# A change to a kernel

A Trainium2 kernel in raw Bass. Each change is traced through the code before it is run; then its result is given, and at the end why.

## The inputs

From the reference program:

~~~python
kernel_name = 'mk_adj_ffn_d4_adj_r2_8b2232'
~~~

The reference program's inputs, by name, type and shape:

~~~text
x: float32 [64, 128, 128]
adj: float32 [64, 128, 128]
L0_gnn_W_rel: float32 [128, 128]
L0_gnn_b_rel: float32 [128]
L0_gnn_W_root: float32 [128, 128]
L0_gnn_ln_gamma: float32 [128]
L0_gnn_ln_beta: float32 [128]
L0_ffn_U_i: float32 [128, 128]
L0_ffn_V_i: float32 [128, 128]
L0_ffn_b_i: float32 [128]
L0_ffn_U_f: float32 [128, 128]
L0_ffn_V_f: float32 [128, 128]
L0_ffn_b_f: float32 [128]
L0_ffn_U_c: float32 [128, 128]
L0_ffn_V_c: float32 [128, 128]
L0_ffn_b_c: float32 [128]
L0_ffn_U_o: float32 [128, 128]
L0_ffn_V_o: float32 [128, 128]
L0_ffn_b_o: float32 [128]
L1_gnn_weight: float32 [256, 128]
L1_gnn_bias: float32 [128]
L1_ffn_Wr: float32 [128, 8]
L1_ffn_br: float32 [8]
L1_ffn_W1: float32 [8, 128, 256]
L1_ffn_b1: float32 [8, 256]
L1_ffn_W2: float32 [8, 256, 128]
L1_ffn_b2: float32 [8, 128]
L1_ffn_gamma: float32 [128]
L1_ffn_beta: float32 [128]
L2_gnn_Wq: float32 [128, 128]
L2_gnn_Wk: float32 [128, 128]
L2_gnn_Wv: float32 [128, 128]
L2_gnn_Wo: float32 [128, 128]
L2_gnn_bo: float32 [128]
L2_ffn_Wr: float32 [128, 8]
L2_ffn_W1s: float32 [128, 512]
L2_ffn_b1s: float32 [512]
L2_ffn_W2s: float32 [512, 128]
L2_ffn_b2s: float32 [128]
L2_ffn_W1p: float32 [8, 128, 512]
L2_ffn_b1p: float32 [8, 512]
L2_ffn_W2p: float32 [8, 512, 128]
L2_ffn_b2p: float32 [8, 128]
L3_gnn_weight: float32 [128, 128]
L3_gnn_bias: float32 [128]
L3_ffn_router_w: float32 [32, 128]
L3_ffn_router_b: float32 [32]
L3_ffn_W1: float32 [32, 128, 32]
L3_ffn_b1: float32 [32, 32]
L3_ffn_W2: float32 [32, 32, 128]
L3_ffn_b2: float32 [32, 128]
~~~

## The kernel

This version passes the check below. Parts that the changes do not touch are left out, as marked.

~~~python
import concourse.bass as bass
from concourse import mybir
from contextlib import ExitStack
FP32 = mybir.dt.float32
INT32 = mybir.dt.int32
UINT32 = mybir.dt.uint32
ALU = mybir.AluOpType
ACT = mybir.ActivationFunctionType
AX = mybir.AxisListType
P = 128
B, T, H = 64, 128, 128
G = 4
NG = B // G
GW = G * T
# ... lines 15 to 26 left out
E3, F3 = 32, 32
# ... lines 28 to 47 left out
def in_turn(n, parts):
    depth = max(lag for lag, _ in parts)
    for j in range(n + depth):
        for lag, emit in parts:
            if 0 <= j - lag < n:
                emit(j - lag)
def unrolled(n, parts):
    in_turn(n, [(lag, lambda i, emit=emit: emit(i, i % 2, i // 2)) for lag, emit in parts])
def reused(eng, sem, i, lag, per=1):
    if isinstance(i, int) and i < lag:
        return
    eng.wait_ge(sem, (i - (lag - 1)) * per)
def program(nc, a, out):
    ctx = ExitStack()
    with ctx:
# ... lines 63 to 68 left out
        def lb(name, shape, dt=FP32):
            return layers[0].enter_context(nc.sbuf_tensor(name, shape, dt))
# ... lines 71 to 80 left out
        X = sb("X", [P, B * H])
# ... lines 82 to 86 left out
        PS = [BANKS[:, k, :] for k in range(8)]
        ident = sb("ident", [P, P])
        ones = sb("ones", [P, P])
# ... lines 90 to 94 left out
        MV = sb("MV", [P, 2, G, 2])
        RS = sb("RS", [P, 2, 5, G])
# ... lines 97 to 99 left out
        WA = sb("WA", [P, 2, GW])
# ... lines 101 to 104 left out
        WF = sb("WF", [P, 2, GW])
# ... lines 106 to 108 left out
        def cols(t, i, w=GW, at=0, n=None):
            n = w if n is None else n
            return t[:, i * w + at:i * w + at + n] if isinstance(i, int) else t[:, bass.ds(i * w + at, n)]
        def tile(t, k):
            return t[:, k * T:(k + 1) * T]
# ... lines 114 to 121 left out
        def wait_apart(eng, sem, value):
            value = value if isinstance(value, int) else eng.to_reg(value)
            eng.wait_ge(setup.const, 1)
            eng.wait_ge(sem, value)
# ... lines 126 to 138 left out
        def normalise(v, i, par, dst, mv, rs, row, s_done):
            for k in range(G):
                last = v.tensor_scalar(tile(dst[:, par], k), cols(X, i, GW, k * H, H), mv[:, par, k, 0:1],
                                       rs[:, par, row, k:k + 1], ALU.subtract, ALU.mult)
            last.then_inc(s_done, 1)
# ... lines 144 to 175 left out
        with nc.Block() as block:
# ... lines 177 to 185 left out
            def _(v):
                def stats(i, par, half):
                    wait_apart(v, (s.in0, s.in1)[par], 32 * half + 32)
                    statistics(v, i, par, STATS, MV, s.raw, s.mv)
                def norm(i, par, half):
                    v.wait_ge(s.r2, i + 1)
                    reused(v, s.h_ps, i, 2)
                    normalise(v, i, par, WA, MV, RS, 4, s.xn)
                    normalise(v, i, par, WC, MV, RS, 1, s.t4)
                    v.wait_ge(s.t4, i + 1)
                    v.tensor_tensor(cols(X, i), cols(X, i), WC[:, par], ALU.add).then_inc(s.x1, 1)
                def add(i, par, half):
                    v.wait_ge(s.back, i + 1)
                    v.wait_ge(s.x1, i + 1)
                    v.tensor_tensor(cols(X, i), cols(X, i), PS[4], ALU.add).then_inc(s.x2, 1)
                    wait_apart(v, s.x2, i + 1)
                    statistics(v, i, par, STATSB, MVB, s.raw2, s.mv2)
                def norm2(i, par, half):
# ... lines 204 to 208 left out
            def _(pool):
                def dev(i, par, half):
                    inverse_deviation(pool, i, par, MV, RS, s.mv, s.var, s.rstd)
                    pool.wait_ge(s.rstd, i + 1)
                    pool.tensor_tensor(RS[:, par, 2, :], MV[:, par, :, 1], RS[:, par, 1, :], ALU.mult).then_inc(s.t1, 1)
                    pool.wait_ge(s.t1, i + 1)
                    pool.tensor_tensor(RS[:, par, 3, :], RS[:, par, 2, :], RS[:, par, 1, :], ALU.mult).then_inc(s.t2, 1)
                    pool.wait_ge(s.t2, i + 1)
                    pool.tensor_tensor(RS[:, par, 2, :], RS[:, par, 3, :], epsilon[:], ALU.add).then_inc(s.t3, 1)
                    pool.wait_ge(s.t3, i + 1)
                    pool.tensor_tensor(RS[:, par, 3, :], RS[:, par, 2, :], mhalf[:], ALU.pow).then_inc(s.t3b, 1)
                    pool.wait_ge(s.t3b, i + 1)
                    pool.tensor_tensor(RS[:, par, 4, :], RS[:, par, 3, :], RS[:, par, 1, :], ALU.mult).then_inc(s.r2, 1)
# ... lines 222 to 225 left out
            def _(pe):
# ... lines 227 to 230 left out
                def hT(i, par, half):
                    pe.wait_ge(s.xn, i + 1)
# ... lines 233 to 261 left out
            def _(act):
                def adjT(i, par, half):
                    act.wait_ge(s.adjT_ps, i + 1)
                    act.copy(cols(AT, i), PS[0]).then_inc(s.adjT, 1)
                def hT(i, par, half):
                    act.wait_ge(s.h_ps, i + 1)
                    reused(act, s.conv, i, 2)
                    act.activation(WB[:, par], PS[1], ACT.Identity, scale=W["g0"][:], bias=W["be0"][:]).then_inc(s.hT, 1)
# ... lines 270 to 272 left out
                def relu(i, par, half):
                    act.wait_ge(s.conv, i + 1)
                    reused(act, s.back, i, 2)
                    act.activation(WD[:, par], PS[3], ACT.Relu, bias=W["b0"][:]).then_inc(s.relu, 1)
                def xT(i, par, half):
                    act.wait_ge(s.x_ps, i + 1)
# ... lines 279 to 296 left out
        with nc.Block() as block:
# ... lines 298 to 308 left out
            def _(pe):
                half = STEPS * B // 2
                def inputs(j, par, gate_at, part):
                    gate = "ico"[gate_at]
                    pe.matmul(PS[2 * gate_at + par][:, part * half:(part + 1) * half], wr["U" + gate][:],
                              cols(FEAT, j, STEPS * B, part * half, half), start=(part == 0), stop=False,
                              skip_group_check=True)
                def turn(j, par, prefetch):
                    for u in range(STEPS):
                        step = j * STEPS + u
                        pe.wait_ge(s.h if step else s.zero, step if step else 2)
                        for gate_at, (gate, sem) in enumerate(zip("ico", (s.i, s.g, s.o))):
                            pe.matmul(PS[2 * gate_at + par][:, u * B:(u + 1) * B], wr["V" + gate][:],
                                      cols(HS, j, STEPS * B, u * B, B), start=False, stop=True,
                                      skip_group_check=True).then_inc(sem, 1)
# ... lines 324 to 334 left out
            def _(act):
                def turn(j, par):
                    for u in range(STEPS):
                        step, sp_ = j * STEPS + u, u % 2
                        for at, (gate, made, done, f) in enumerate((("i", s.i, s.it, ACT.Sigmoid), ("c", s.g, s.gt, ACT.Tanh),
                                                                    ("o", s.o, s.ot, ACT.Sigmoid))):
                            act.wait_ge(made, step + 1)
                            act.activation(gates[:, at, sp_, :], PS[2 * at + par][:, u * B:(u + 1) * B], f,
                                           bias=wr["b" + gate][:]).then_inc(done, 1)
# ... lines 344 to 371 left out
        s = sems("l1", "w in0 in1 sum inv inv2 adjn adjT_ps adjT h h_ps x1 raw mv var rstd xn x_ps xT xw_ps xw conv relu back x2 "
# ... lines 373 to 379 left out
        with nc.Block() as block:
# ... lines 381 to 391 left out
            def _(pool):
                def hidden(i, par, half):
                    reused(pool, s.h_ps, i, 2)
                    src = HS_v[:, G * i:G * i + G, :] if isinstance(i, int) else HS_v[:, bass.ds(i * G, G), :]
                    pool.tensor_copy(WF[:, par].rearrange("p (b t) -> p b t", b=G), src).then_inc(s.h, 1)
# ... lines 397 to 402 left out
            def _(v):
                def rows(i, par, half):
                    v.wait_ge((s.in0, s.in1)[par], 16 * half + 16)
                    v.reduce_sum(ROWS[:, par, 0, :], STAGE[:, par].rearrange("p (b j) -> p b j", b=G), AX.X).then_inc(s.sum, 1)
# ... lines 407 to 415 left out
                def add(i, par, half):
                    v.wait_ge(s.h_ps, i + 1)
                    v.tensor_tensor(cols(X, i), cols(X, i), PS[0], ALU.add).then_inc(s.x1, 1)
                    wait_apart(v, s.x1, i + 1)
                    statistics(v, i, par, STATS, MV, s.raw, s.mv)
                def norm(i, par, half):
                    v.wait_ge(s.rstd, i + 1)
                    reused(v, s.x_ps, i, 2)
                    normalise(v, i, par, WA, MV, RS, 1, s.xn)
                def add2(i, par, half):
                    v.wait_ge(s.back, i + 1)
                    v.tensor_tensor(cols(X, i), cols(X, i), PS[5], ALU.add).then_inc(s.x2, 1)
                    wait_apart(v, s.x2, i + 1)
                    statistics(v, i, par, STATSB, MVB, s.raw2, s.mv2)
                def norm2(i, par, half):
# ... lines 431 to 435 left out
            def _(pe):
# ... lines 437 to 444 left out
                def xT(i, par, half):
                    pe.wait_ge(s.xn, i + 1)
# ... lines 447 to 467 left out
                def feat(i, par, half):
# ... lines 469 to 474 left out
            def _(act):
# ... lines 476 to 479 left out
                def xT(i, par, half):
                    act.wait_ge(s.x_ps, i + 1)
# ... lines 482 to 487 left out
                def relu(i, par, half):
                    act.wait_ge(s.conv, i + 1)
                    reused(act, s.back, i, 2)
                    act.activation(WD[:, par], PS[4], ACT.Relu, bias=b1g[:]).then_inc(s.relu, 1)
                def feat(i, par, half):
# ... lines 493 to 496 left out
                    last.then_inc(s.feat, 1)
                act.wait_ge(s.w, 3 * 16)
                pipelined(act, NG, [(3, relu), (2, xT), (2, adjT), (2, xw), (4, feat)])
        s = sems("route", "w br lg m nm e sm rs rw ld l1 l2 scl sc m2 nm2 e2 sm2 rs2 rw2 top idx d ed den w1 w2 idf "
# ... lines 501 to 522 left out
        with nc.Block() as block:
            @block.sync
            def _(sp):
                sp.dma_start(wr1[:], a["L1_ffn_Wr"]).then_inc(s.w, 16)
                sp.dma_start(br1[:], a["L1_ffn_br"].partition_broadcast(B)).then_inc(s.w, 16)
# ... lines 528 to 530 left out
                sp.dma_start(gam[:], a["L1_ffn_gamma"].partition_broadcast(P)).then_inc(load_e1, 16)
                sp.dma_start(bet[:], a["L1_ffn_beta"].partition_broadcast(P)).then_inc(load_e1, 16)
# ... lines 533 to 537 left out
            def _(pe):
                pe.wait_ge(s.w, 4 * 16)
                pe.matmul(PS[0][0:B, 0:E1], XM[:], wr1[:], start=True, stop=True).then_inc(s.lg, 1)
                pe.wait_ge(s.rw, 1)
                pe.matmul(PS[1][0:B, 0:E1], ones[0:B, 0:B], R[:, 4, :], start=True, stop=True).then_inc(s.ld, 1)
# ... lines 543 to 554 left out
            def _(act):
                act.wait_ge(s.nm, 1)
                act.activation(R[:, 2, :], R[:, 0, :], ACT.Exp, bias=c1[:, 0:1], accum_out=c1[:, 1:2]).then_inc(s.e, 1)
                act.wait_ge(s.nm2, 1)
                act.activation(R[:, 8, :], R[:, 6, :], ACT.Exp, bias=c1[:, 2:3], accum_out=c1[:, 3:4]).then_inc(s.e2, 1)
# ... lines 560 to 562 left out
            def _(v):
                v.wait_ge(s.w, 4 * 16)
                v.wait_ge(s.lg, 1)
                v.scalar_tensor_tensor(R[:, 0, :], PS[0][0:B, 0:E1], 1.0 / T, br1[:], ALU.mult, ALU.add).then_inc(s.m, 1)
                v.wait_ge(s.m, 1)
                v.tensor_reduce(c1[:, 0:1], R[:, 0, :], AX.X, ALU.max, negate=True).then_inc(s.nm, 1)
# ... lines 569 to 581 left out
                v.tensor_reduce(c1[:, 2:3], R[:, 6, :], AX.X, ALU.max, negate=True).then_inc(s.nm2, 1)
# ... lines 583 to 587 left out
                v.max(R[:, 12, :], R[:, 10, :]).then_inc(s.top, 1)
                v.wait_ge(s.top, 1)
                v.max_index(IDXU[:], R[:, 12, :], R[:, 10, :]).then_inc(s.idx, 1)
                v.tensor_tensor(R[:, 11, 0:1], R[:, 12, 1:2], R[:, 12, 0:1], ALU.subtract).then_inc(s.d, 1)
                v.wait_ge(s.idx, 1)
                v.tensor_copy(IDXF[:], IDXU[:]).then_inc(s.idf, 1)
# ... lines 594 to 600 left out
                v.wait_ge(s.idf, 1)
                v.tensor_scalar(R[:, 15, :], iota8[0:B, :], IDXF[:, 0:1], R[:, 13, 0:1], ALU.is_equal, ALU.mult).then_inc(s.wd1, 1)
                v.tensor_scalar(R[:, 16, :], iota8[0:B, :], IDXF[:, 1:2], R[:, 13, 1:2], ALU.is_equal, ALU.mult).then_inc(s.wd2, 1)
# ... lines 604 to 616 left out
                v.tensor_scalar(ONEH1[:], PS[3][0:E1, 2 * B:4 * B], PIDX1[0:E1, 0:1], None, ALU.is_equal).then_inc(s.oneh, 1)
# ... lines 618 to 630 left out
        with nc.Block() as block:
# ... lines 632 to 641 left out
            def _(pool):
# ... lines 643 to 646 left out
                def beta(i):
                    if i % G == 0:
                        x = cols(X, i // G).rearrange("p (b h) -> p b h", b=G)
                        pool.tensor_tensor(x, x, bet[:].unsqueeze(1).to_broadcast([P, G, H]), ALU.add).then_inc(s.bet, 1)
# ... lines 651 to 683 left out
            def _(act):
                def gelu(i):
                    act.wait_ge(s.h_ps, i + 1)
                    reused(act, s.y_ps, i, 2)
                    for k in range(2):
                        for c in range(C1):
                            last = act.activation(tile(HB[:, i % 2], k * C1 + c), tile(PS[i % 2], k * C1 + c), ACT.Gelu,
                                                  bias=BT1[:, c, 2 * i + k:2 * i + k + 1])
                    last.then_inc(s.gelu, 1)
                def first(i):
                    act.wait_ge(s.y_ps, i + 1)
                    reused(act, s.z, i, 2)
                    act.activation(M1[:, i % 2, 0:H], tile(PS[2 + i % 2], 0), ACT.Copy, scale=WBC[:, 2 * i:2 * i + 1]).then_inc(s.m1, 1)
                in_turn(B, [(0, gelu), (1, first)])
            @block.vector
            def _(v):
# ... lines 700 to 704 left out
                def stats(i):
# ... lines 706 to 710 left out
                def norm(i):
                    v.scalar_tensor_tensor(D1[:, i % 2, 0:H], Z1[:, i % 4, :], MVB[:, i % 2, 0, 0:1], gam[:], ALU.subtract, ALU.mult
                                           ).then_inc(s.n, 1)
# ... lines 714 to 722 left out
        s = sems("l2a", "w zero raw mv var rstd xn x_ps xT keep v_ps v x1 scaled")
# ... lines 724 to 729 left out
        with nc.Block() as block:
            @block.sync
            def _(sp):
# ... lines 733 to 737 left out
                sp.dma_start(bo_b[:], a["L2_gnn_bo"].partition_broadcast(P)).then_inc(s.w, 16)
# ... lines 739 to 744 left out
            def _(pool):
# ... lines 746 to 750 left out
                def keep(i, par, half):
                    pool.wait_ge(s.xT, i + 1)
                    pool.tensor_copy(cols(FEAT, i), WB[:, par]).then_inc(s.keep, 1)
                    pool.wait_ge(s.xn, i + 1)
                    x = cols(X, i).rearrange("p (b h) -> p b h", b=G)
                    pool.tensor_tensor(x, x, bo_b[:].unsqueeze(1).to_broadcast([P, G, H]), ALU.add).then_inc(s.x1, 1)
# ... lines 757 to 759 left out
            def _(v):
                def stats(i, par, half):
                    statistics(v, i, par, STATS, MV, s.raw, s.mv)
                def norm(i, par, half):
                    v.wait_ge(s.rstd, i + 1)
                    reused(v, s.x_ps, i, 2)
                    normalise(v, i, par, WA, MV, RS, 1, s.xn)
# ... lines 767 to 770 left out
            def _(pe):
                def xT(i, par, half):
                    pe.wait_ge(s.xn, i + 1)
# ... lines 774 to 784 left out
            def _(act):
                def xT(i, par, half):
                    act.wait_ge(s.x_ps, i + 1)
# ... lines 788 to 790 left out
                def values(i, par, half):
                    act.wait_ge(s.v_ps, i + 1)
                    act.copy(cols(VAL, i), PS[1]).then_inc(s.v, 1)
                pipelined(act, NG, [(2, values), (1, xT)])
        s = sems("att", "zero qk_ps qk score top ex pT pTa vp pv inv ot y x1")
# ... lines 796 to 801 left out
        NEGMAX = lb("NEGMAX", [P, 2, HEADS])
        with nc.Block() as block:
# ... lines 804 to 865 left out
            def _(act):
# ... lines 867 to 870 left out
                def exps(i, par, half):
                    reused(act, s.pT, i, 2, 2)
                    for k in range(2):
                        act.wait_ge(s.top, 2 * i + k + 1)
                        for n in range(4):
                            j, c = 2 * k + n // 2, n % 2
                            last = act.activation(tile(EXS[:, par], 4 * k + n), tile(PS[j], c), ACT.Exp,
                                                  bias=NEGMAX[:, par, 4 * k + n:4 * k + n + 1])
# ... lines 879 to 881 left out
            def _(v):
                def tops(i, par, half):
                    reused(v, s.ex, i, 2, 2)
                    for k in range(2):
                        v.wait_ge(s.score, 2 * i + k + 1)
                        v.tensor_reduce(NEGMAX[:, par, 4 * k:4 * k + 4].rearrange("p (j c) -> p j c", j=2),
                                        BANKS[:, 2 * k:2 * k + 2, 0:NC * T].rearrange("p j (c t) -> p j c t", c=NC),
                                        AX.X, ALU.max, negate=True).then_inc(s.top, 1)
# ... lines 890 to 903 left out
                def add(i, par, half):
                    v.wait_ge(s.y, i + 1)
                    v.tensor_tensor(cols(X, i, H), cols(X, i, H), PS[4][:, 0:H], ALU.add).then_inc(s.x1, 1)
                pipelined(v, B, [(1, tops), (2, weigh), (2, divide), (3, add)])
        layer()
        s = sems("rt2", "w blank ctab raw mv var rstd xn x_ps xT lg_ps lg top idx idf d th w2 oh m ms car rk rb pp pf pos ids twin sent "
# ... lines 910 to 941 left out
        sent2 = nc.dram_tensor("scratch_sent2", (ROWS2, ROW2), FP32, kind="Internal").ap()
# ... lines 943 to 946 left out
        with nc.Block() as block:
            @block.sync
            def _(sp):
# ... lines 950 to 955 left out
                sp.dma_start(B2BC[:].rearrange("p e d -> p (e d)"),
                             a["L2_ffn_b2p"].rearrange("e d -> (e d)").partition_broadcast(P)).then_inc(load_e2, 16)
                sp.dma_start(B2SH[:], a["L2_ffn_b2s"].partition_broadcast(P)).then_inc(load_e2, 16)
                sp.wait_ge(s.ctab, 4)
                for k in range(E2):
                    sp.dma_start(sent2[E2 * CAP2 + k * P:E2 * CAP2 + (k + 1) * P, :], NONE2[:, E2 + k:E2 + k + ROW2]).then_inc(s.blank, 16)
                sp.wait_ge(s.blank, 1 + E2 * 16)
            @block.gpsimd
            def _(pool):
# ... lines 965 to 983 left out
                for r in range(R_SEND):
                    pool.wait_ge(s_sent[r], 2 * G * 16 * len(range(r, NG, R_SEND)))
            @block.tensor
            def _(pe):
                def xT(i):
                    pe.wait_ge(s.xn, i + 1)
# ... lines 990 to 992 left out
                    last.then_inc(s.x_ps, 1)
                def logits(i):
                    pe.wait_ge(s.xT, i + 1)
                    reused(pe, s.lg, i, 1)
# ... lines 997 to 1015 left out
                def rank(i):
# ... lines 1017 to 1021 left out
                    pe.matmul(dst, UPPER[:], MR[:, i % 4].rearrange("p g e -> p (g e)"), start=True, stop=False, skip_group_check=True)
                    for k in range(G - 1):
                        rest = MR[:, i % 4, k, :].unsqueeze(1).to_broadcast([P, G - 1 - k, E2])
                        pe.matmul(PS[6][:, (k + 1) * E2:G * E2].rearrange("p (g e) -> p g e", e=E2), ones[:], rest,
                                  start=False, stop=False, skip_group_check=True)
                    before = CAR[:, i % 4, :].unsqueeze(1).to_broadcast([P, G, E2])
                    pe.matmul(dst.rearrange("p (g e) -> p g e", e=E2), ones[:], before,
                              start=False, stop=True, skip_group_check=True).then_inc(s.rk, 1)
                pe.wait_ge(s.w, 16)
                pe.wait_ge(s.ctab, 4)
                in_turn(NG, [(1, xT), (2, logits), (2, up), (5, rank), (3, down)])
            @block.scalar
            def _(act):
                def xT(i):
                    act.wait_ge(s.x_ps, i + 1)
# ... lines 1037 to 1039 left out
                def twin(i):
                    act.wait_ge(s.xn, i + 1)
                    act.copy(OUTBOX[:, i % R_SEND, 1, :, 0:H], OUTBOX[:, i % R_SEND, 0, :, 0:H]).then_inc(s.twin, 1)
                def gelu(i):
# ... lines 1044 to 1046 left out
                    for c in range(C2):
                        act.wait_ge(s.h_ps, i * C2 + c + 1)
                        act.activation(HSH[:, i % 2, c * GW:(c + 1) * GW], PS[2 + c % 2], ACT.Gelu,
                                       bias=b1_2[:, c:c + 1]).then_inc(s.gelu, 1)
                def th(i):
                    act.wait_ge(s.d, i + 1)
                    act.activation(TH[:, i % 2, 1, :], TH[:, i % 2, 0, :], ACT.Tanh, scale=0.5).then_inc(s.th, 1)
                in_turn(NG, [(1, xT), (3, th), (2, gelu), (2, twin)])
            @block.vector
            def _(v):
                def stats(i):
                    statistics(v, i, i % 2, STATS, MV, s.raw, s.mv)
                def norm(i):
                    slot, par = i % R_SEND, i % 2
                    v.wait_ge(s.rstd, i + 1)
                    if i >= R_SEND:
                        v.wait_ge(s_sent[slot], 2 * G * 16 * (i // R_SEND))
                    v.tensor_copy(OUTBOX_I[:, slot, :, :, H], IDS[:, :, G * i:G * i + G]).then_inc(s.ids, 1)
                    for k in range(G):
                        last = v.tensor_scalar(OUTBOX[:, slot, 0, k, 0:H], cols(X, G * i + k, H), MV[:, par, k, 0:1],
                                               RS[:, par, 1, k:k + 1], ALU.subtract, ALU.mult)
                    last.then_inc(s.xn, 1)
                def top(i):
                    par = i % 2
                    v.wait_ge(s.lg_ps, i + 1)
                    v.tensor_copy(LG[:, par].rearrange("p g e -> p (g e)"), PS[1][:, 0:G * E2]).then_inc(s.lg, 1)
                    wait_apart(v, s.lg, i + 1)
                    for k in range(G):
                        last = v.max(TOP[:, par, k, :], LG[:, par, k, :])
                    last.then_inc(s.top, 1)
                    wait_apart(v, s.top, i + 1)
                    reused(v, s.th, i, 2)
                    v.tensor_tensor(TH[:, par, 0, :], TOP[:, par, :, 1], TOP[:, par, :, 0], ALU.subtract).then_inc(s.d, 1)
                    for k in range(G):
                        last = v.max_index(IDX[:, par, k, :], TOP[:, par, k, :], LG[:, par, k, :])
                    last.then_inc(s.idx, 1)
                def choice(i):
                    par, ring = i % 2, i % 4
                    v.wait_ge(s.idx, i + 1)
                    v.tensor_copy(IDXG[:, par], IDX[:, par, :, 0:2]).then_inc(s.idf, 1)
# ... lines 1087 to 1089 left out
                    v.wait_ge(s.idf, i + 1)
                    v.tensor_tensor(OH[:, i], iota8[:].unsqueeze(1).unsqueeze(1).to_broadcast([P, G, 2, E2]),
                                    IDXG[:, par].unsqueeze(3).to_broadcast([P, G, 2, E2]), ALU.is_equal).then_inc(s.oh, 1)
# ... lines 1093 to 1096 left out
                    v.reduce_sum(MS[:], MR[:, ring].rearrange("p g e -> p e g"), AX.X).then_inc(s.ms, 1)
                    v.wait_ge(s.ms, i + 1)
                    v.tensor_tensor(CAR[:, (i + 1) % 4, :], CAR[:, ring, :], MS[:], ALU.add).then_inc(s.car, 1)
                def place(i):
# ... lines 1101 to 1104 left out
                    v.tensor_tensor(PP[:], OH[:, i], RB[:].unsqueeze(2).to_broadcast([P, G, 2, E2]), ALU.mult).then_inc(s.pp, 1)
                    v.wait_ge(s.pp, i + 1)
                    v.reduce_sum(PFA[:, i], PP[:], AX.X).then_inc(s.pf, 1)
                    v.wait_ge(s.pf, i + 1)
                    v.tensor_copy(POS[:, :, G * i:G * i + G].rearrange("p n g -> p g n"), PFA[:, i]).then_inc(s.pos, 1)
                def add(i):
                    v.wait_ge(s.y, i + 1)
                    v.tensor_tensor(cols(X, i), cols(X, i), PS[4 + i % 2], ALU.add).then_inc(s.add, 1)
                v.wait_ge(s.ctab, 4)
                in_turn(NG, [(1, norm), (0, stats), (3, top), (6, place), (4, choice), (4, add)])
# ... lines 1115 to 1131 left out
        BT = room(4096, C2 * NT2).rearrange("p (c t) -> p c t", c=C2)
# ... lines 1133 to 1143 left out
        with nc.Block() as block:
            @block.gpsimd
            def _(pool):
# ... lines 1147 to 1156 left out
                in_turn(NT2, [(0, send)])
# ... lines 1158 to 1160 left out
            def _(sp):
                def load(t):
# ... lines 1163 to 1165 left out
                    sp.dma_start(XI[:, t % R_IN, :], sent2[bass.ds(r, P), :]).then_inc(s_in[t % R_IN], 16)
# ... lines 1167 to 1172 left out
                for e in range(E2):
                    r = sp.value_load(ZROW[0:1, e:e + 1]).with_bounds(min_val=0, max_val=ROWS2 - P)
                    sp.dma_start(sent2[bass.ds(r, P), :], NONE2[:, e:e + ROW2]).then_inc(s.blank, 16)
                sp.wait_ge(s.tab, 1)
                sp.wait_ge(s.blank, E2 * 16)
                in_turn(NT2, [(0, load), (1, first)])
            @block.tensor
            def _(pe):
                pe.matmul(PS[7][:, 0:E2], ones[:], CAR[:, NG % 4, :], start=True, stop=True).then_inc(s.tot, 1)
# ... lines 1182 to 1209 left out
                in_turn(NT2, [(0, turn), (1, up), (2, down)])
            @block.scalar
            def _(act):
                def gelu(t):
                    act.wait_ge(s.h_ps, t + 1)
                    reused(act, s.y_ps, t, R_H)
                    for c in range(C2):
                        last = act.activation(tile(HR[:, t % R_H], c), tile(PS[2 + t % 2], c), ACT.Gelu,
                                              bias=BT[:, c, t:t + 1])
                    last.then_inc(s.gelu, 1)
                act.wait_ge(s.bt, 1)
                in_turn(NT2, [(1, gelu)])
            @block.vector
            def _(v):
# ... lines 1224 to 1232 left out
                v.tensor_tensor(CUP[:], TRI[:], NTF[:].unsqueeze(1).to_broadcast([P, E2, E2]), ALU.mult).then_inc(s.cu, 1)
                v.wait_ge(s.cu, 1)
                v.reduce_sum(CUM[:], CUP[:], AX.X).then_inc(s.cu, 1)
                v.wait_ge(s.cu, 2)
                v.tensor_tensor(GE, TT.unsqueeze(2).to_broadcast([P, NT2, E2]), CUM[:].unsqueeze(1).to_broadcast([P, NT2, E2]),
                                ALU.is_ge).then_inc(s.ge, 1)
                v.wait_ge(s.ge, 1)
                v.reduce_sum(TOE, GE, AX.X).then_inc(s.sel, 1)
                v.tensor_tensor(PRP, GE, NTF[:].unsqueeze(1).to_broadcast([P, NT2, E2]), ALU.mult).then_inc(s.prp, 1)
                v.wait_ge(s.prp, 1)
                v.reduce_sum(PREV, PRP, AX.X).then_inc(s.prv, 1)
# ... lines 1244 to 1248 left out
                v.tensor_scalar(ONEH, EOF[:], PIDX[:, 0:1], None, ALU.is_equal).then_inc(s.oneh, 1)
# ... lines 1250 to 1258 left out
                v.tensor_tensor(B2BC[:], B2BC[:], B2SH[:].unsqueeze(1).to_broadcast([P, E2, H]), ALU.add).then_inc(s.b2, 1)
# ... lines 1260 to 1272 left out
                                    B2BC[:].rearrange("p e d -> p (e d)")[:, bass.ds(e * H, H)], ALU.add).then_inc(s.y, 1)
                v.wait_ge(s.b2, 1)
                in_turn(NT2, [(0, xT), (2, result)])
# ... lines 1276 to 1282 stand in the diff
        dwn = lb("dwn", [H, H])
# ... lines 1284 to 1295 stand in the diff
        RB3 = lb("RB3", [P, G, E3])
        PP3 = lb("PP3", [P, G, E3])
        PF3 = lb("PF3", [P, 2, G])
        EBASE3 = lb("EBASE3", [P, G, E3])
# ... lines 1300 to 1308 left out
        sent3 = nc.dram_tensor("scratch_sent3", (ROWS3, ROW3), FP32, kind="Internal").ap()
        R_SEND3 = 7
        s_sent3 = (s.sent0, s.sent1, s.sent2, s.sent3, s.sent4, s.sent5, s.sent6)
# ... lines 1312 to 1314 left out
        load_e3 = ctx.enter_context(nc.semaphore("load_e3"))
        with nc.Block() as block:
            @block.sync
            def _(sp):
# ... lines 1319 to 1325 stand in the diff
                        rows = made2[n * B * T + i * GW:n * B * T + (i + 1) * GW, :].rearrange("(k p) h -> p k h", k=G)
                        sp.dma_start(GOT[:, i % 3, n, :].rearrange("p (k h) -> p k h", k=G), rows).then_inc(s_got[i % 3], 16)
                def later(i):
                    if i == 0:
# ... lines 1330 to 1334 left out
                    if i >= 1 and i < 9:
                        for k in range(4 * (i - 1), 4 * i):
                            sp.dma_start(sent3[E3 * CAP3 + k * P:E3 * CAP3 + (k + 1) * P, :], NONE3[:, E3 + k:E3 + k + ROW3]
                                         ).then_inc(s.blank, 16)
                in_turn(NG, [(0, fetch), (2, later)])
                sp.wait_ge(s.blank, 1 + E3 * 16)
            @block.gpsimd
            def _(pool):
# ... lines 1343 to 1347 left out
                pool.memset(CAR3[:, 0, :], 0.0).then_inc(s.ctab, 1)
                pool.affine_select(out=UPPER3[:], in_=ones[:], compare_op=ALU.is_gt, fill=0.0, base=0,
                                   pattern=[[1, P]], channel_multiplier=-1).then_inc(s.ctab, 1)
                pool.wait_ge(s.blank, 1)
                pool.iota(NONE3[:, H + 2:H + 2 + 2 * E3].bitcast(INT32), [[P, 2 * E3]], base=B * T, channel_multiplier=1
                          ).then_inc(s.ctab, 1)
                def dev(i):
                    inverse_deviation(pool, i, i % 2, MV, RS, s.mv, s.var, s.rstd)
                def dev2(i):
                    inverse_deviation(pool, i, i % 2, MVB, RSB, s.mv2, s.var2, s.rstd2)
                def send(i):
                    pool.wait_ge(s.pos, i + 1)
                    pool.wait_ge(s.twin, i + 1)
                    for k in range(G):
                        b = G * i + k
                        pool.indirect_dma_start(out=sent3, out_offset=bass.IndirectOffsetOnAxis(ap=POS3[:, b:b + 1], axis=0),
                                                in_=OUTBOX3[:, i % R_SEND3, k, :], in_offset=None).then_inc(s_sent3[i % R_SEND3], 16)
                in_turn(NG, [(0, dev), (2, dev2), (6, send)])
                for r in range(R_SEND3):
                    pool.wait_ge(s_sent3[r], G * 16 * len(range(r, NG, R_SEND3)))
            @block.tensor
            def _(pe):
                def xT(i):
                    pe.wait_ge(s.xn, i + 1)
                    reused(pe, s.xT, i, 1)
                    transpose4(pe, PS[0], WA[:, i % 2], s.x_ps)
                def support(i):
# ... lines 1375 to 1379 left out
                def conv(i):
                    bank = PS[2 + i % 2]
                    reused(pe, s.x1, i, 2)
                    pe.matmul(bank.rearrange("p (g h) -> p g h", g=G), ones[0:1, :], b3row[:].unsqueeze(1).to_broadcast([1, G, H]),
                              start=True, stop=False, skip_group_check=True)
                    pe.wait_ge(s.sw, i + 1)
                    for k in range(G):
                        last = pe.matmul(tile(bank, k), cols(AT, i, GW, k * T, T), tile(WC2[:, i % 2], k),
                                         start=False, stop=(k == G - 1), skip_group_check=True)
                    last.then_inc(s.conv, 1)
                def feat(i):
                    pe.wait_ge(s.xn2, i + 1)
                    reused(pe, s.f, i, 1)
                    for k in range(G):
                        last = pe.transpose(tile(PS[4], k), tile(WE[:, i % 2], k), ident[:])
# ... lines 1395 to 1403 stand in the diff
                    if i:
                        pe.wait_ge(s.car, i)
                        pe.wait_ge(s.rb, i)
                    dst = PS[6][:, 0:G * E3]
                    pe.matmul(dst, UPPER3[:], HOT[:, i % 4].rearrange("p g e -> p (g e)"), start=True, stop=False, skip_group_check=True)
                    for k in range(G - 1):
                        rest = HOT[:, i % 4, k, :].unsqueeze(1).to_broadcast([P, G - 1 - k, E3])
                        pe.matmul(PS[6][:, (k + 1) * E3:G * E3].rearrange("p (g e) -> p g e", e=E3), ones[:], rest,
                                  start=False, stop=False, skip_group_check=True)
                    before = CAR3[:, i % 4, :].unsqueeze(1).to_broadcast([P, G, E3])
                    pe.matmul(dst.rearrange("p (g e) -> p g e", e=E3), ones[:], before,
                              start=False, stop=True, skip_group_check=True).then_inc(s.rk, 1)
                pe.wait_ge(s.w, 4 * 16)
                pe.wait_ge(s.dws, 1)
                pe.wait_ge(s.ctab, 2)
# ... lines 1419 to 1424 stand in the diff
                    act.copy(WB[:, i % 2], PS[0]).then_inc(s.xT, 1)
                def support(i):
                    act.wait_ge(s.sw_ps, i + 1)
                    reused(act, s.conv, i, 2)
                    act.copy(WC2[:, i % 2], PS[1]).then_inc(s.sw, 1)
                def norm2(i):
# ... lines 1431 to 1433 left out
                    for k in range(G):
                        last = act.activation(tile(WE[:, par], k), cols(X, G * i + k, H), ACT.Identity,
                                              scale=OUTBOX3[:, slot, k, H:H + 1], bias=OUTBOX3[:, slot, k, H + 1:H + 2])
                    last.then_inc(s.xn2, 1)
                    act.copy(OUTBOX3[:, slot, :, 0:H], cols(X, i).rearrange("p (k h) -> p k h", k=G)).then_inc(s.twin, 1)
                def feat(i):
# ... lines 1440 to 1446 stand in the diff
                    v.wait_ge(s_got[i % 3], 2 * 16 * (i // 3 + 1))
                    for n in range(2):
                        for k in range(G):
                            b = G * i + k
                            x = cols(X, b, H)
                            last = v.scalar_tensor_tensor(x, GOT[:, i % 3, n, k * H:(k + 1) * H], GATES[:, n, b:b + 1], x,
                                                          ALU.mult, ALU.add)
                        last.then_inc((s.half, s.used)[n], 1)
# ... lines 1455 to 1464 stand in the diff
                    wait_apart(v, s.x1, i + 1)
                    statistics(v, i, i % 2, STATSB, MVB, s.raw2, s.mv2)
                def shift(i):
# ... lines 1468 to 1472 left out
                    v.tensor_copy(OUTBOX3[:, slot, :, H], RSB[:, par, 1, :])
                    v.scalar_tensor_tensor(OUTBOX3[:, slot, :, H + 1], MVB[:, par, :, 0], -1.0, RSB[:, par, 1, :], ALU.mult, ALU.mult
                                           ).then_inc(s.nb, 1)
# ... lines 1476 to 1499 stand in the diff
                    v.tensor_tensor(CAR3[:, (i + 1) % 4, :], CAR3[:, ring, :], MS3[:], ALU.add).then_inc(s.car, 1)
                def place(i):
                    v.wait_ge(s.rk, i + 1)
# ... lines 1503 to 1507 left out
                    v.reduce_sum(PF3[:, i % 2, :], PP3[:], AX.X).then_inc(s.pf, 1)
# ... lines 1509 to 1514 left out
                v.wait_ge(s.posw, 1)
                v.tensor_tensor(w3[:], dw[:], dwn[:], ALU.subtract).then_inc(s.dw, 1)
                v.wait_ge(s.dw, 1)
# ... lines 1518 to 1524 stand in the diff
        NQ = NT3 // 4
        out_rows = out.rearrange("b t h -> (b t) h")
        R3, RG3 = 24, 6
# ... lines 1528 to 1547 left out
        TRI3 = WA[:].rearrange("p a n -> p (a n)").rearrange("p (e f) -> p e f", e=E3)
# ... lines 1549 to 1557 left out
        with nc.Block() as block:
            @block.gpsimd
            def _(pool):
# ... lines 1561 to 1570 left out
                in_turn(NT3, [(0, send)])
# ... lines 1572 to 1574 left out
            def _(sp):
                def load(t):
# ... lines 1577 to 1579 left out
                    sp.dma_start(XI3[:, t % R3, :], sent3[bass.ds(r, P), :]).then_inc(s_in3[t % R3], 16)
                sp.wait_ge(s.zr, 1)
                for e in range(0, E3 // 2):
                    r = sp.value_load(ZROW3[0:1, e:e + 1]).with_bounds(min_val=0, max_val=ROWS3 - P)
                    sp.dma_start(sent3[bass.ds(r, P), :], NONE3[:, e:e + ROW3]).then_inc(s.blank, 16)
# ... lines 1585 to 1589 left out
                def bias(t):
# ... lines 1591 to 1595 left out
                in_turn(NT3, [(0, load), (2, bias)])
            @block.tensor
            def _(pe):
                pe.matmul(PS[7][:, 0:E3], ones[:], CAR3[:, NG % 4, :], start=True, stop=True).then_inc(s.tot, 1)
# ... lines 1600 to 1610 left out
                def turn(t):
                    pe.wait_ge(s.xn, t + 1)
# ... lines 1613 to 1630 left out
                def down(t):
                    q = t // 4
                    if t % 4 == 3:
                        reused(pe, s.y, q, 2)
                        pe.wait_ge(s_b3[q % 3], 16 * (q // 3 + 1))
                        pe.matmul(PS[6 + q % 2], ones[0:1, :], B2S3[:, q % 3, :], start=True, stop=False)
# ... lines 1637 to 1641 left out
                in_turn(NT3, [(0, turn), (0, keep_warm), (1, up), (2, flip), (4, down)])
            @block.scalar
            def _(act):
                def hidden(t):
                    q = t // 4
                    if t % 4 == 3:
                        act.wait_ge(s.hT_ps, q + 1)
                        reused(act, s.y_ps, q, 2)
                        act.activation(HT3[:, q % 2, :], tile(PS[4], q % 2), ACT.Relu, bias=BT3[:, q:q + 1]).then_inc(s.hT, 1)
# ... lines 1651 to 1658 left out
                for e in range(E3 // 2, E3):
                    r = act.value_load(ZROW3[0:1, e:e + 1]).with_bounds(min_val=0, max_val=ROWS3 - P)
                    act.dma_start(sent3[bass.ds(r, P), :], NONE3[:, e:e + ROW3]).then_inc(s.blank, 16)
# ... lines 1662 to 1664 left out
                in_turn(NT3, [(0, second), (4, hidden)])
            @block.vector
            def _(v):
# ... lines 1668 to 1676 left out
                v.tensor_tensor(CUP3, TRI3, NTF3[:].unsqueeze(1).to_broadcast([P, E3, E3]), ALU.mult).then_inc(s.cu, 1)
                v.wait_ge(s.cu, 1)
                v.reduce_sum(CUM3[:], CUP3, AX.X).then_inc(s.cu, 1)
# ... lines 1680 to 1683 left out
                v.reduce_sum(TOE3, LE3, AX.X).then_inc(s.sel, 1)
                v.wait_ge(s.prp, 1)
                v.reduce_sum(PREV3, PRP3, AX.X).then_inc(s.prv, 1)
# ... lines 1687 to 1691 left out
                v.tensor_scalar(OHT3, iota32[:], EOF3, None, ALU.is_equal).then_inc(s.oh, 1)
# ... lines 1693 to 1703 left out
                def norm(t):
                    v.wait_ge(s_in3[t % R3], 16 * (t // R3 + 1))
                    reused(v, s.t_ps, t, 4)
                    v.tensor_scalar(XN3[:, t % 4, :], XI3[:, t % R3, 0:H], XI3[:, t % R3, H:H + 1],
                                    XI3[:, t % R3, H + 1:H + 2], ALU.mult, ALU.add).then_inc(s.xn, 1)
# ... lines 1709 to 1728 left out
                in_turn(NT3, [(0, norm), (1, xT), (2, raw), (6, result)])
# ... lines 1730 to 1752 left out
~~~

## The check

Each version is built for the chip and then run in the instruction-level simulator with its race detector on. The run must end, and the outputs must be finite and agree with the reference within bounds. A version can fail by a data race, a semaphore race, a deadlock, NaN or inf, wrong values, a read of memory that it has not written, or a refusal by the build. The simulator fills memory that was never written with NaN and refuses most reads of bytes that still belong to an earlier tile.

## Change 1, to the kernel above

~~~diff
--- before.py
+++ after.py
@@ -1276,7 +1276,7 @@
         layer()
         s = sems("l3", "w raw mv var rstd xn x_ps xT sw_ps sw conv x1 raw2 mv2 var2 rstd2 nb xn2 ids twin f_ps f "
                        "lg_ps lg top idx idf hot ms car rk rb pp pf pos neg posw dw dws g1 ctab got0 got1 got2 half used blank "
-                       "sent0 sent1 sent2 sent3 sent4 sent5 sent6")
+                       "shift1 sent0 sent1 sent2 sent3 sent4 sent5 sent6")
         s_got = (s.got0, s.got1, s.got2)
         GOT = EXP[:, 0:3 * 2 * GW].rearrange("p (a n k) -> p a n k", a=3, n=2)
         dw = lb("dw", [H, H])
@@ -1284,12 +1284,11 @@
         w3 = lb("w3", [H, H])
         b3row = lb("b3row", [1, H])
         rw3 = lb("rw3", [H, E3])
-        rb3 = lb("rb3", [P, E3])
+        rbrow = lb("rbrow", [1, E3])
+        NB3 = lb("NB3", [P, 2, G])
         iota32 = lb("iota32", [P, E3])
-        LG3 = lb("LG3", [P, 2, G, E3])
         TOP3 = lb("TOP3", [P, 2, G, 8])
         IDX3 = lb("IDX3", [P, 2, G, 8], UINT32)
-        IDXG3 = lb("IDXG3", [P, 2, G, 8])
         HOT = lb("HOT", [P, 4, G, E3])
         CAR3 = lb("CAR3", [P, 4, E3])
         MS3 = lb("MS3", [P, E3])
@@ -1319,7 +1318,7 @@
                 sp.dma_start(w3[:], a["L3_gnn_weight"]).then_inc(s.w, 16)
                 sp.dma_start(b3row[:], a["L3_gnn_bias"].rearrange("(o h) -> o h", o=1)).then_inc(s.w, 16)
                 sp.dma_start(rw3[:], a["L3_ffn_router_w_T"]).then_inc(s.w, 16)
-                sp.dma_start(rb3[:], a["L3_ffn_router_b"].partition_broadcast(P)).then_inc(s.w, 16)
+                sp.dma_start(rbrow[:], a["L3_ffn_router_b"].rearrange("(o h) -> o h", o=1)).then_inc(s.w, 16)
                 def fetch(i):
                     reused(sp, s.used, i, 3)
                     for n in range(2):
@@ -1395,9 +1394,12 @@
                     last.then_inc(s.f_ps, 1)
                 def logits(i):
                     pe.wait_ge(s.f, i + 1)
-                    reused(pe, s.lg, i, 1)
-                    for k in range(G):
-                        last = pe.matmul(PS[5][:, k * E3:(k + 1) * E3], tile(WF[:, i % 2], k), rw3[:], start=True, stop=True)
+                    reused(pe, s.idx, i, 1)
+                    pe.matmul(PS[5][:, 0:G * E3].rearrange("p (g e) -> p g e", g=G), ones[0:1, :],
+                              rbrow[:].unsqueeze(1).to_broadcast([1, G, E3]), start=True, stop=False, skip_group_check=True)
+                    for k in range(G):
+                        last = pe.matmul(PS[5][:, k * E3:(k + 1) * E3], tile(WF[:, i % 2], k), rw3[:],
+                                         start=False, stop=(k == G - 1), skip_group_check=True)
                     last.then_inc(s.lg_ps, 1)
                 def rank(i):
                     pe.wait_ge(s.hot, i + 1)
@@ -1419,6 +1421,13 @@
                 in_turn(NG, [(2, conv), (1, xT), (5, rank), (4, logits), (1, support), (3, feat)])
             @block.scalar
             def _(act):
+                def norm(i):
+                    act.wait_ge(s.shift1, i + 1)
+                    reused(act, s.x_ps, i, 2)
+                    for k in range(G):
+                        last = act.activation(tile(WA[:, i % 2], k), cols(X, G * i + k, H), ACT.Identity,
+                                              scale=RS[:, i % 2, 1, k:k + 1], bias=NB3[:, i % 2, k:k + 1])
+                    last.then_inc(s.xn, 1)
                 def xT(i):
                     act.wait_ge(s.x_ps, i + 1)
                     reused(act, s.sw_ps, i, 2)
@@ -1440,7 +1449,7 @@
                     act.wait_ge(s.f_ps, i + 1)
                     reused(act, s.lg_ps, i, 2)
                     act.copy(WF[:, i % 2], PS[4]).then_inc(s.f, 1)
-                in_turn(NG, [(1, xT), (1, support), (3, norm2), (3, feat)])
+                in_turn(NG, [(1, norm), (1, xT), (1, support), (3, norm2), (3, feat)])
             @block.vector
             def _(v):
                 def combine(i):
@@ -1455,10 +1464,11 @@
                         v.wait_ge((s.half, s.used)[n], i + 1)
                 def stats(i):
                     statistics(v, i, i % 2, STATS, MV, s.raw, s.mv)
-                def norm(i):
+                def shift1(i):
                     v.wait_ge(s.rstd, i + 1)
-                    reused(v, s.x_ps, i, 2)
-                    normalise(v, i, i % 2, WA, MV, RS, 1, s.xn)
+                    reused(v, s.xn, i, 2)
+                    v.scalar_tensor_tensor(NB3[:, i % 2, :], MV[:, i % 2, :, 0], -1.0, RS[:, i % 2, 1, :], ALU.mult, ALU.mult
+                                           ).then_inc(s.shift1, 1)
                 def add(i):
                     v.wait_ge(s.conv, i + 1)
                     v.scalar_tensor_tensor(cols(X, i), PS[2 + i % 2], 0.0, cols(X, i), ALU.max, ALU.add).then_inc(s.x1, 1)
@@ -1476,24 +1486,19 @@
                 def top(i):
                     par = i % 2
                     v.wait_ge(s.lg_ps, i + 1)
-                    v.tensor_tensor(LG3[:, par], PS[5][:, 0:G * E3].rearrange("p (g e) -> p g e", g=G),
-                                    rb3[:].unsqueeze(1).to_broadcast([P, G, E3]), ALU.add).then_inc(s.lg, 1)
-                    wait_apart(v, s.lg, i + 1)
-                    for k in range(G):
-                        last = v.max(TOP3[:, par, k, :], LG3[:, par, k, :])
+                    for k in range(G):
+                        last = v.max(TOP3[:, par, k, :], PS[5][:, k * E3:(k + 1) * E3])
                     last.then_inc(s.top, 1)
                     wait_apart(v, s.top, i + 1)
                     for k in range(G):
-                        last = v.max_index(IDX3[:, par, k, :], TOP3[:, par, k, :], LG3[:, par, k, :])
+                        last = v.max_index(IDX3[:, par, k, :], TOP3[:, par, k, :], PS[5][:, k * E3:(k + 1) * E3])
                     last.then_inc(s.idx, 1)
                 def choice(i):
                     par, ring = i % 2, i % 4
                     v.wait_ge(s.idx, i + 1)
-                    v.tensor_copy(IDXG3[:, par], IDX3[:, par]).then_inc(s.idf, 1)
-                    v.wait_ge(s.idf, i + 1)
                     reused(v, s.rk, i, 3)
                     v.tensor_tensor(HOT[:, ring], iota32[:].unsqueeze(1).to_broadcast([P, G, E3]),
-                                    IDXG3[:, par, :, 0].unsqueeze(2).to_broadcast([P, G, E3]), ALU.is_equal).then_inc(s.hot, 1)
+                                    IDX3[:, par, :, 0].unsqueeze(2).to_broadcast([P, G, E3]), ALU.is_equal).then_inc(s.hot, 1)
                     v.wait_ge(s.hot, i + 1)
                     v.reduce_sum(MS3[:], HOT[:, ring].rearrange("p g e -> p e g"), AX.X).then_inc(s.ms, 1)
                     v.wait_ge(s.ms, i + 1)
@@ -1518,7 +1523,7 @@
                 v.tensor_scalar(dw[:], w3[:], SPARSITY, None, ALU.mult).then_inc(s.dws, 1)
                 v.wait_ge(s.g1, 1)
                 v.wait_ge(s.ctab, 3)
-                in_turn(NG, [(1, norm), (3, shift), (0, combine), (0, stats), (6, place), (5, choice), (2, add), (4, top)])
+                in_turn(NG, [(1, shift1), (3, shift), (0, combine), (0, stats), (6, place), (5, choice), (2, add), (4, top)])
         s = sems("ex3", "tot ai bi nt b0 tri cu zr blank ge sel prp prv ex dd row oh flip oneh tab bb bt xn t_ps xT h_ps h hT_ps hT y_ps y "
                         "in0 in1 in2 in3 in4 in5 in6 in7 in8 in9 in10 in11 in12 in13 in14 in15 in16 in17 in18 in19 in20 in21 in22 in23 out0 out1 out2 out3 out4 out5 w2a w2b w2c diag b2sel b2out b2a b2b b2c")
         NT3 = B * T // P + E3
~~~

### Trace

1. The hunks in order.
- Semaphores: `shift1` is added to the `l3` list. `lg` and `idf` lose their users.
- Buffers: `rb3` [P,32], `LG3` and `IDXG3` go. `rbrow` [1,32] and `NB3` [P,2,G] come.
- Sync: the fourth weight load now fills `rbrow` instead of `rb3`, still on `s.w`.
- Tensor `logits`: the wait moves from `s.lg` to `s.idx`. A K=1 bias matmul opens bank `PS[5]`, and four matmuls add to it.
- Scalar: a new `norm` reads `X`, `RS[:, par, 1]` and `NB3`, writes `WA`, and increments `s.xn`. It runs at lag 1, ahead of `xT`.
- Vector: `norm` becomes `shift1`, which writes `NB3`. `top` reads `PS[5]` directly, and `choice` compares against uint32 `IDX3`.

2. Load of `rbrow`. The old source was `partition_broadcast(P)` into [P,E3], so the bias is one row of 32 values, and `"(o h) -> o h", o=1` gives [1,32]. Loads on `s.w` are w3, b3row, rw3, rbrow: 4×16 = 64. The Tensor queue has `pe.wait_ge(s.w, 4 * 16)` before its loop, so `rbrow` is written before `logits(0)`. The Vector engine no longer reads that operand.

3. `PS[5]` accumulation. The bias matmul has stationary `ones[0:1,:]` (K=1, M=128) and a moving operand of 4×32 = 128 columns, with `start=True`. It overwrites columns 0..127 and sets their written bits in all four quadrants. The next four have `start=False`, so each adds its 32 columns. The Trainium skill's PSUM page says a matmul without the first flag adds where the bit is set, which gives bias plus logits. The 512 bytes lie in one bank.

4. Can `logits(i)` overwrite the bank while `top(i-1)` reads it? `reused(pe, s.idx, i, 1)` waits for idx ≥ i. That increment comes from the last `max_index` of `top(i-1)`, which follows `wait_apart(v, s.top, i)`, so both the `max` and `max_index` reads are over. For i=1 the wait is idx ≥ 1; for i=15 (NG=16) it is 15. The reverse direction is held by `v.wait_ge(s.lg_ps, i + 1)`. VectorE may read PSUM, and each instruction has only one PSUM tensor.

5. `choice` without the copy. `v.wait_ge(s.idx, i + 1)` now stands directly before the `HOT` write and orders the read of `IDX3`. Stream elements are converted to fp32, and indices below 32 are exact. Does `top(i+2)` overwrite `IDX3[par]` too early? `choice(i)` runs at j=i+5 and contains `v.wait_ge(s.hot, i + 1)`; `top(i+2)` is at j=i+6. Ordered.

6. `WA` and `NB3`. Slot 0 of `WA` is rewritten by `norm(2)` after `reused(act, s.x_ps, 2, 2)`, x_ps ≥ 1, so the transposes of group 0 are done. `NB3` slot 0 is rewritten by `shift1(2)` after xn ≥ 1, so `norm(0)` is done. `norm(i)` waits shift1 ≥ i+1, and `shift1` itself had waited on rstd, so the reads of `NB3` and `RS` are ordered after their writes. `X` is also ready, since `combine` ends with its wait on `s.used`. The later overwrite of `X` by `add(i)` follows conv(i), which depends on xn through x_ps, xT, sw_ps and sw.

7. `RS` had its reader moved from Vector to Scalar. What keeps the Pool's `dev(i+2)`, which rewrites `RS[:, par, 1, :]`, behind `norm(i)`? Formerly the reader `normalise` stood in the Vector queue at j=i+1 ahead of `stats(i+2)` at j=i+2, whose `s.mv` increment releases `dev(i+2)`. Now the reader is on another queue, so a chain from `s.xn` to that `s.mv` increment, or a Pool wait on `s.xn`, is needed.

8. First trips, i=0.
- Vector j=1: `shift1(0)` makes shift1=1; then `combine(1)`, `stats(1)` make mv=2.
- Vector j=2: `shift1(1)` waits rstd ≥ 2; its `reused(v, s.xn, 1, 2)` returns with no wait since 1 < 2. Then `combine(2)` waits for its load, and `stats(2)` makes mv=3. `add(0)` comes after `stats` in the same trip.
- Pool j=2: `dev(2)` is first in the trip and writes `RS[:, 0, ...]`; its parameters are only `s.mv, s.var, s.rstd`.
- Scalar: `norm(0)` waits only for shift1 ≥ 1, then reads `RS[:, 0, 1, k:k+1]` four times.

No wait joins the end of `norm(0)` to `dev(2)`. The load of group 2 has `reused(sp, s.used, 2, 3)`, which returns at once. The first Vector wait on xn is in `shift1(2)`, xn ≥ 1, but that also waits rstd ≥ 3, so it comes after `dev(2)` has written.

9. Do later trips close? For i=1, before `stats(3)` the Vector queue has xn ≥ 1 (`norm(0)` only) and conv ≥ 1; in the Tensor queue `conv(0)` precedes `xT(1)` at j=2. So `norm(1)` against `dev(3)` is open. For i=2, xn ≥ 2 and conv ≥ 2 cover `norm(1)` only, so it is open too. For i=3, `top(0)` at j=4 waits for `logits(0)`, issued after `xT(3)` had waited xn ≥ 4; that orders `norm(3)` before `stats(5)`. From there to the last trip the chain holds. The gap is groups 0, 1 and 2.

10. The body of `inverse_deviation` is left out. Its call passes no semaphore that Scalar increments, and for groups 0 to 2 the printed lines give no edge. Pool's `dev2` comes after `dev(2)` in that trip, and `send`, at lag 6, has not begun.

11. Deadlock check. Trip j: `shift1(j-1)` is first on Vector, then `norm(j-1)` on Scalar, `xT(j-1)` on Tensor, `logits(j-4)`, `top(j-4)`. `rank(j-5)` needs `choice(j-5)`, which precedes `top(j-4)`. There is no cycle.

12. Forecast. The router changes hold. The moved reader of `RS[:, par, 1]` has no ordering against Pool's rewrite two groups later for groups 0 to 2. Timing would usually let `norm(0)` finish first, so values may come out right, but a detector of unordered accesses should report Scalar reading and Pool writing the same SBUF bytes.

Verdict before the run: it fails with a data race (chance of passing: 10 in 100).

### Result

The version failed with a data race.

~~~text
RaceCondition: Single-core race (core 0)
WRITE(RS) without proper synchronization with prior op READ(RS) which is Activation instruction #2308, but this WRITE is only synchronized with Activation instructions through #2307.
Prior Instruction I-27976 : ACT Activation wait:S[l3_shift1]>=1 out=[dt.float32@WA_set:[[1024, 128], [1, 128]]] in=[dt.float32@X_set:[[8192, 128], [1, 128]], dt.float32@NB3_set:[[8, 128], [1, 1]], dt.float32@RS_set+4:[[40, 128], [1, 1]], 0] func=ActivationFunctionType.Identity 
Current Instruction I-26988 :  PL TensorTensor wait:S[l3_var]>=3 out=[dt.float32@RS_set+4:[[40, 128], [1, 4]]] in=[dt.float32@RS_set:[[40, 128], [1, 4]], dt.float32@mhalf_set:[[4, 128], [1, 4]]] op=AluOpType.pow  update:S[l3_rstd]++1
~~~

## Trying a fix

Step 8 found this. The READ is `norm(0)`, Activation #2308; the WRITE is `dev(2)`'s `pow` into `RS` row 1, waiting on `l3_var` >= 3. Pool is covered only through #2307. `dev` must itself wait for `s.xn`, which also closes step 9's groups 1 and 2.

~~~diff
--- before.py
+++ after.py
@@ -1352,4 +1352,5 @@
                           ).then_inc(s.ctab, 1)
                 def dev(i):
+                    reused(pool, s.xn, i, 2)
                     inverse_deviation(pool, i, i % 2, MV, RS, s.mv, s.var, s.rstd)
                 def dev2(i):
~~~

`dev(i)` now waits for xn >= i-1, the last activation of `norm(i-2)`, before touching its `RS` slot. That norm needs `shift1(i-2)` and rstd i-1, both from earlier Pool work, so no cycle forms. No buffer or semaphore is added. The remaining risk is a fault in the PSUM router path or the uint32 comparison that the early race hid. Chance of passing: 88 in 100.

The patched version passed the check.

The simulator accepts the order that `reused(pool, s.xn, i, 2)` adds; the patched version was not run on a chip. The patch cures the fault and keeps the whole change. It gives up any overlap of `dev(i)` with `norm(i-2)`. The forecast puts `shift1(i-2)` down to "earlier Pool work": its increment comes from Vector's `v.scalar_tensor_tensor(NB3[:, i % 2, :]`, which itself follows Pool's `rstd`. No cycle follows.

## Why change 1 failed

The deciding rule, from the Trainium skill's architecture page, is that engines run independently and unsynchronised access to one memory is a real hazard. In the kernel before the change `normalise` stood on the Vector queue ahead of `stats(i+2)`, so its in-order position came before the `s.mv` increment that releases Pool's rewrite. A chip could normalise with group 2's deviation; no run shows whether its timing ever does so.

The trace in hindsight. The forecast was right, and by the real cause. Steps 7 and 8 decided it and hold.

Step 5 is loose in one place: `reused(v, s.rk, i, 3)` stands between `v.wait_ge(s.idx, i + 1)` and the `HOT` write, so the wait is not directly before it, though the order it gives is the same. The message shows only the pair of group 0. That the pairs of groups 1 and 2 are open too rests on step 9's reading of the printed waits; part of `shift`, which stands ahead of `stats` in the Vector trip, is left out.

Step 10 rested on the left-out body of `inverse_deviation`; the message settles that doubt for group 0. Step 12's "Timing would usually let `norm(0)` finish first" is a guess that no run shows. The patched version supports the closing of the router, `PS[5]` and deadlock doubts in the simulator only.

To carry over. When a read of a double-buffered tile moves to another engine, find which wait used to hold the buffer's next writer behind that read, often only the old engine's queue order before a later increment. Then run the first few trips, where reuse guards return without waiting.
